# A change to a kernel

A Trainium2 kernel in raw Bass. Each change is traced through the code before it is run; then its result is given, and at the end why.

## The inputs

From the reference program:

~~~python
kernel_name = 'mk_seq_preln_d1_jaxref_r8_7d34bc'
_drawn_inputs = setup_inputs
def setup_inputs(seed: int=0):
    np.random.seed(seed)
    _w = jnp.asarray
    def _L0_attn_setup():
        import jax, jax.numpy as jnp
        import numpy as np
        key = jax.random.key(seed)
        k1, k2, k3 = jax.random.split(key, 3)
        N, S, D = (8, 256, 128)
        x = jax.random.normal(k1, (N, S, D), dtype=jnp.float32)
        std = np.sqrt(2.0 / D).astype(np.float32)
        w_lhs = jax.random.normal(k2, (1, 1, D), dtype=jnp.float32) * std
        w_rhs = jax.random.normal(k3, (1, 1, D), dtype=jnp.float32) * std
        return {'x': x, 'w_lhs': w_lhs, 'w_rhs': w_rhs}
    _L0_attn_in = _L0_attn_setup()
    def _L0_ffn_setup():
        import math
        import jax, jax.numpy as jnp
        import numpy as np
        TOP_K = 2
        _GELU_C = math.sqrt(2.0 / math.pi)
        def gelu_new(x):
            return 0.5 * x * (1.0 + jnp.tanh(_GELU_C * (x + 0.044715 * x * x * x)))
        key = jax.random.key(seed)
        ks = jax.random.split(key, 6)
        B, T, C, E, H = (2, 256, 128, 8, 512)
        s_in = 1.0 / math.sqrt(C)
        s_hid = 1.0 / math.sqrt(H)
        return {'x': jax.random.normal(ks[0], (B, T, C), dtype=jnp.float32), 'router_w': jax.random.normal(ks[1], (E, C), dtype=jnp.float32) * s_in, 'w_fc': jax.random.normal(ks[2], (E, C, H), dtype=jnp.float32) * s_in, 'b_fc': jax.random.normal(ks[3], (E, H), dtype=jnp.float32) * 0.02, 'w_proj': jax.random.normal(ks[4], (E, H, C), dtype=jnp.float32) * s_hid, 'b_proj': jax.random.normal(ks[5], (E, C), dtype=jnp.float32) * 0.02}
    _L0_ffn_in = _L0_ffn_setup()
    _d = {'L0_attn_x': _L0_attn_in['x'], 'L0_attn_w_lhs': _L0_attn_in['w_lhs'], 'L0_attn_w_rhs': _L0_attn_in['w_rhs'], 'L0_ffn_router_w': _L0_ffn_in['router_w'], 'L0_ffn_w_fc': _L0_ffn_in['w_fc'], 'L0_ffn_b_fc': _L0_ffn_in['b_fc'], 'L0_ffn_w_proj': _L0_ffn_in['w_proj'], 'L0_ffn_b_proj': _L0_ffn_in['b_proj']}
    _x0 = _d['L0_attn_x']
    _d['L0_attn_x'] = jax.random.normal(jax.random.fold_in(jax.random.key(seed), 1), (4, 1024, 128), dtype=_x0.dtype)
    del _x0
    return _d
def setup_inputs(seed=0):
    import zlib
    import numpy as np
    out = dict(_drawn_inputs(seed))
    spreads = {}
    factors = {'L0_ffn_b_fc': 6.116, 'L0_ffn_b_proj': 4.093}
    for name, (base, spread) in spreads.items():
        noise = np.random.default_rng([zlib.crc32(name.encode()), seed]).standard_normal(out[name].shape)
        drawn = base * np.exp(spread * noise) if base else spread * noise
        out[name] = jnp.asarray(drawn.astype(out[name].dtype))
    for name, factor in factors.items():
        out[name] = (out[name] * factor).astype(out[name].dtype)
    return out
~~~

## The kernel

This version passes the check below. Parts that the changes do not touch are left out, as marked.

~~~python
from contextlib import ExitStack
import concourse.bass as bass
from concourse import mybir
P = 128
F32 = mybir.dt.float32
F32R = mybir.dt.float32r
F16 = mybir.dt.float16
U32 = mybir.dt.uint32
I32 = mybir.dt.int32
ALU = mybir.AluOpType
ACT = mybir.ActivationFunctionType
AX_X = mybir.AxisListType.X
RMAX = bass.bass_isa.ReduceOp.max
EPS = 1e-5
TOP = 2.0 ** 14
def preln_attention_moe(nc, x, w_lhs, w_rhs, router_wT, w_fc, b_fc, w_proj, b_proj, out):
    NT = x.shape[1]
    D = x.shape[2]
    E = router_wT.shape[1]
    HID = w_fc.shape[2]
    HC = HID // P
    B = 4
    BT = NT // B
    S = BT * P
    N = NT * P
    K = 2
    ROW = D + 2
    H = 2
    W = H * P
    NB = 8
    NTILES = -(-((K * N + E * (W - 1)) // W) // NB) * NB
    EARLY = ((K * (N - S) - E * (W - 1)) // W) // NB * NB
    assert EARLY == 2 * NB
    NH = 4
    slots = nc.dram_tensor("slots", [E * N, ROW], F32, kind="Internal").ap()
    SPARE = K * N + E * W
    results = nc.dram_tensor("results", [SPARE + NTILES * W, D], F32, kind="Internal").ap()
    assert D == P and NT % (B * 8) == 0 and E == 8
    with ExitStack() as ctx:
        def sb(name, shape, dt):
            return ctx.enter_context(nc.sbuf_tensor(name, shape, dt))
        def sem(name):
            return ctx.enter_context(nc.semaphore(name))
        TU = BT // 2
        UNITS = 2 * B
        HALF = TU * P
        AUG = D + 1 + E
        RING = 12
        assert HALF == 512 and TU == 4
        res = sb("res", [P, NT, D], F32)
        h_all = sb("h_all", [P, 2 * BT * AUG], F32)
        h_aug = h_all[:, :].rearrange("p (a t c) -> p a t c", a=2, t=BT)
        hT_hi = sb("hT_hi", [P, 2, S], F32R)
        hT_lo = sb("hT_lo", [P, 2, S], F32R)
        q_hi = sb("q_hi", [P, 2, S], F32R)
        q_lo = sb("q_lo", [P, 2, S], F32R)
        prob = sb("prob", [P, RING * HALF], F32)
        probT = prob[:, :].rearrange("p (a n) -> p a n", a=RING)
        neg_piece = sb("neg_piece", [P, 2, TU, 2], F32)
        neg_max = sb("neg_max", [P, 2, TU], F32)
        neg_cols = sb("neg_cols", [P, TU, P], F32)
        neg_rows = sb("neg_rows", [P, HALF], F32R)
        ones_r = sb("ones_r", [P, P], F32R)
        inv_sum = sb("inv_sum", [P, 2, TU], F32)
# ... lines 65 to 82 left out
        h2 = sb("h2", [P, TU, D], F32)
        raw_fc = sb("raw_fc", [P, E * HID], F32)
        raw_proj = sb("raw_proj", [P, E * HID], F32)
        wfc_hi = sb("wfc_hi", [P, E, HID], F16)
        wfc_lo = sb("wfc_lo", [P, E, HID], F16)
        wpr = raw_proj[:, :].rearrange("p (e c d) -> p e c d", e=E, c=HC)
        slots_in = sb("slots_in", [P, NB * H * ROW], F32)
        bfc = sb("bfc", [P, E, HC], F32)
# ... lines 91 to 94 left out
        piece_peak = sb("piece_peak", [P, BT], F32)
        peak = sb("peak", [P, 1], F32)
        peaks = sb("peaks", [P, 1], F32)
        pow2 = sb("pow2", [P, 1], F32)
        scale_up = sb("scale_up", [P, 1], F32)
# ... lines 100 to 112 left out
        slot_f = sb("slot_f", [P, BT, K], F32)
        slot = sb("slot", [P, NT, K], I32)
        next_slot = sb("next_slot", [P, E], F32)
        row_id = sb("row_id", [P, NT, K], F32)
        before = sb("before", [P, P], F16)
        ones16 = sb("ones16", [P, P], F16)
        stage = sb("stage", [P, 2, BT, K, ROW], F32)
        empty = raw_fc[:, 0:E * H * ROW].rearrange("p (e h r) -> p e h r", e=E, h=H)
        region = sb("region", [P, E], F32)
        count = sb("count", [P, E], F32)
# ... lines 123 to 125 left out
        last_row = sb("last_row", [P, E], F32)
        tile_id = sb("tile_id", [P, NTILES], F32)
        past = sb("past", [P, NTILES, E], F32)
        first = sb("first", [P, E], F32)
        used = sb("used", [P, E], F32)
# ... lines 131 to 148 left out
        biased = h_all[:, NH * W:2 * NH * W].rearrange("p (a h d) -> p a h d", a=NH, h=H)
        hid = raw_fc[:, :].rearrange("p (a c n) -> p a c n", a=NH, c=HC)
        gated_all = prob[:, 0:NB * H * D].rearrange("p (a h d) -> p a h d", a=NB, h=H)
        gated = [[gated_all[:, a, h, :] for h in range(H)] for a in range(NB)]
        result_row = [sb(f"result_row{a}", [P, H], I32) for a in range(NB)]
        row_gate = sb("row_gate", [P, NB, H], F32)
        bank = [ctx.enter_context(nc.psum_tensor(f"bank{i}", [P, 512], F32)) for i in range(2)]
        sc_ps = ctx.enter_context(nc.psum_tensor("sc_ps", [P, 4, 512], F32))
        av_ps = ctx.enter_context(nc.psum_tensor("av_ps", [P, 2, 512], F32))
        att = av_ps[:, :, :].rearrange("p a (t c) -> p (a t) c", t=2)
        def rank_at(b):
            return bank[1][:, 0:(BT + 1) * E] if b + 1 < B else av_ps[:, 1, 256:256 + (BT + 1) * E]
# ... lines 161 to 197 left out
        inv_made = sem("inv_made")
        res_made = sem("res_made")
        lgpart_made = sem("lgpart_made")
        lg_made = sem("lg_made")
# ... lines 202 to 212 left out
        gate_exp = sem("gate_exp")
        taken_made = sem("taken_made")
        ranked = sem("ranked")
        ranks_made = sem("ranks_made")
        ranks_kept = sem("ranks_kept")
        slots_made = sem("slots_made")
        meta_made = sem("meta_made")
        peak_made = sem("peak_made")
        peaks_made = sem("peaks_made")
        scales_made = sem("scales_made")
        dve_chain = sem("dve_chain")
        waited_apart = sem("waited_apart")
        w_scaled = sem("w_scaled")
        w_split = sem("w_split")
        empty_made = sem("empty_made")
        emptied = sem("emptied")
        dispatched = [sem(f"dispatched{a}") for a in range(2)]
        table_made = sem("table_made")
        xs_in = [sem(f"xs_in{a}") for a in range(NB)]
        xT_made = sem("xT_made")
        first_turned = sem("first_turned")
        stepped = sem("stepped")
        gelu_done = sem("gelu_done")
        biased_made = sem("biased_made")
        gated_made = sem("gated_made")
        row_made = sem("row_made")
        returned = [sem(f"returned{a}") for a in range(NB)]
        results_in = [sem(f"results_in{b}") for b in range(B)]
        summed = sem("summed")
        added = sem("added")
        stored = sem("stored")
        block = ctx.enter_context(nc.Block())
        N_CONSTS = 20
        FIRST = [(r, c) for r in range(TU) for c in range(2)]
        SECOND = [(4, 0), (5, 0), (4, 1), (6, 0), (5, 1), (7, 0), (6, 1), (7, 1)]
        AGAIN = [(r, 1) for r in range(TU)]
        BLOCKS = FIRST + SECOND + AGAIN
        MAXES = len(FIRST) + len(SECOND)
        EXPS = 2 * BT
        def kept(r):
            return sc_ps[:, r % TU, :]
        def block_bank(n):
            r, c = BLOCKS[n]
            if n < len(FIRST):
                return kept(r) if c == 0 else bank[r % 2][:, :]
            if n < MAXES:
                return bank[(r + 1) % 2][:, :] if c == 0 else kept(r)
            return bank[1][:, :]
        def exp_bank(n):
            i = (n % BT) // 2
            if n % 2 == 0:
                return kept(i)
            return bank[(i + 1) % 2][:, :] if n < BT else bank[1][:, :]
        def exp_rows(n):
            i = (n % BT) // 2
            return (i, TU + i)[n % 2] if n < BT else (TU + i, i)[n % 2]
        SCORED_WITH = {9: 2, 11: 4, 13: 6}
        SCORED = [n for n in range(len(FIRST) + len(SECOND)) if n not in SCORED_WITH]
        SHIFTED = [n for n in range(2 * BT) if n not in (8, 11, 13)]
        GROUP = 4
        def scored_at(b, n):
            return len(SCORED) * b + SCORED.index(n) + 1
        def shifted_at(b, n):
            return len(SHIFTED) * b + sum(m < n for m in SHIFTED) + 1
        def attended_at(m):
            return m // GROUP + 1
        def maxed_at(b, n):
            return MAXES * b + n + 1
        def exp_at(b, n):
            return EXPS * b + n + 1
        def token_tile(u, t):
            return u * TU + t
        PIECES = BT
        def piece(i):
            return raw_fc[:, i * HID:(i + 1) * HID], wfc_hi[:, i, :], wfc_lo[:, i, :]
        def over(ap, n):
            return ap.unsqueeze(1).to_broadcast([P, n, E])
        def per(ap, n):
            return ap.unsqueeze(2).to_broadcast([P, n, E])
        def make_table(eng, link, settle, early, parts=(0, 1)):
            of = slice(0, EARLY) if early else slice(EARLY, NTILES)
            n = of.stop - of.start
            k_, e_, row, last = tile_id[:, of], of_expert[:, of], tile_row[:, of], tile_last[:, of]
            if 0 in parts:
                link(eng.tensor_tensor(count[:, :], next_slot[:, :], region[:, :], ALU.subtract))
                yield
                settle()
                link(eng.tensor_scalar(tiles[:, :], count[:, :], 0.0 if early else float(W - 1), None, ALU.add))
                yield
                settle()
                link(eng.tensor_copy(tiles_i[:, :], tiles[:, :]))
                yield
                settle()
                link(eng.tensor_scalar(tiles_i[:, :], tiles_i[:, :], W.bit_length() - 1, None, ALU.logical_shift_right))
                yield
                settle()
# ... lines 309 to 315 left out
                else:
                    link(eng.tensor_tensor(ends[0][:, :], tiles[:, :], used[:, :], ALU.subtract))
                    yield
                    settle()
                link(eng.tensor_scalar(last_row[:, :], count[:, :], float(-W), 0.0, ALU.add, ALU.max))
                yield
                settle()
                for i in range(3):
                    w = 1 << i
                    eng.tensor_copy(ends[i + 1][:, 0:w], ends[i][:, 0:w])
                    link(eng.tensor_tensor(ends[i + 1][:, w:E], ends[i][:, w:E], ends[i][:, 0:E - w], ALU.add))
                    yield
                    settle()
# ... lines 329 to 331 left out
            if 1 in parts:
# ... lines 333 to 388 left out
                settle()
                link(eng.scalar_tensor_tensor(out=row, in0=e_, scalar=float(N), in1=last, op0=ALU.mult, op1=ALU.add))
                yield
                settle()
# ... lines 393 to 396 left out
                settle()
                link(eng.tensor_reduce(turn_number[:, turns], digits[:, turns, :], AX_X, ALU.add))
                yield
                settle()
# ... lines 401 to 403 left out
                if early:
                    link(eng.tensor_scalar(offset[:, :], first[:, :], float(EARLY), None, ALU.min))
                    yield
                    settle()
                    link(eng.tensor_scalar(used[:, :], ends[3][:, :], float(EARLY), None, ALU.min))
                    yield
                    settle()
# ... lines 411 to 414 left out
        def wait_apart(eng, sem, value):
            eng.wait_ge(sem, value)
            eng.sem_inc(waited_apart, 1)
        def later(i, least=1):
            return not isinstance(i, int) or i >= least
        def run_tiles(eng, load_experts, step, lag, ahead, between):
            for first in range(0, EARLY, NB):
                load_experts(first)
                for a in range(NB):
                    step(first + a, a)
            between()
            last = NTILES // NB - ahead
            with eng.Fori(EARLY // NB, last) as i:
                load_experts(i * NB)
                for a in range(NB):
                    step(i * NB + a, a)
            for first in range(last * NB, NTILES, NB):
                load_experts(first)
                for a in range(NB):
                    step(first + a, a)
            load_experts(NTILES)
            for k in range(NTILES, NTILES + lag):
                step(k, k % NB)
        DIGIT = E.bit_length() - 1
        def no_experts(first):
            pass
        def expert_loader(engine, of):
            def load_digits(turn):
                return engine.value_load(turn_experts[0:1, bass.ds(turn, 1)], min_val=0, max_val=E ** NB - 1)
            def load_experts(first):
                if isinstance(first, int) and first == NTILES:
                    of.update({-3: of[NB - 3], -2: of[NB - 2], -1: of[NB - 1]})
                    return
                turn = first // NB
                if isinstance(first, int) and first == 0:
                    digits = {0: load_digits(turn)}
                else:
                    digits = {-1: load_digits(turn - 1), 0: load_digits(turn)}
                for place in range(-3 if -1 in digits else 0, NB):
                    of[place] = (digits[place // NB] >> (DIGIT * (place % NB))) & (E - 1)
            return load_experts
        def up_ps(a, c):
            return sc_ps[:, 2 * (a % 2) + c // 2, (c % 2) * W:(c % 2 + 1) * W]
        def tile_there(k):
            return not isinstance(k, int) or 0 <= k < NTILES
        def up_at(k):
            return k + 1
        def turned_at(k):
            return k - 1 if not isinstance(k, int) else max(k - 1, 1)
        def down_at(k):
            return k + 4 if not isinstance(k, int) else min(k + 4, NTILES + 2)
        @block.sync
        def _(sp):
            sp.dma_start(res[:, 0:TU, :], x[:, 0:TU, :]).then_inc(x0_in, 16)
            sp.dma_start(res[:, TU:BT, :], x[:, TU:BT, :]).then_inc(x_in[0], 16)
            sp.dma_start(w_d[:, 0:1], w_lhs).then_inc(w_in, 16)
            sp.dma_start(w_d[:, 1:2], w_rhs).then_inc(w_in, 16)
            sp.dma_start(rwT[:, :], router_wT).then_inc(rw_in, 16)
            for b in range(1, B):
                sp.dma_start(res[:, b * BT:(b + 1) * BT, :], x[:, b * BT:(b + 1) * BT, :]).then_inc(x_in[b], 16)
            sp.dma_start(bfc[:, :, :], b_fc).then_inc(small_in, 16)
            sp.dma_start(bpr[:, :, :], b_proj.unsqueeze(0).to_broadcast([P, E, D])).then_inc(small_in, 16)
            sp.dma_start(raw_fc[:, :], w_fc.rearrange("c e h -> c (e h)")).then_inc(wfc_in, 16)
            sp.dma_start(raw_proj[:, :], w_proj.rearrange("p e c d -> p (e c d)")).then_inc(wpr_in, 16)
            sp.wait_ge(emptied, 32)
            sp.wait_ge(dispatched[0], 16 * K * 2 * BT)
            sp.wait_ge(dispatched[1], 16 * K * BT)
            sp.wait_ge(w_split, PIECES)
            sp.wait_ge(table_made, 1)
            def all_dispatched():
                for a in range(2):
                    sp.wait_ge(dispatched[a], 16 * K * 2 * BT)
                sp.wait_ge(table_made, 2)
            def load(k, a):
                start = sp.value_load(tile_start[0:1, bass.ds(k, 1)], min_val=0, max_val=E * N - W)
                if later(k, NB):
                    if isinstance(k, int) and k < NB + 3:
                        sp.wait_ge(stepped, turned_at(k - NB))
                    sp.wait_ge(row_made, k - NB + 2)
                sp.dma_start(xs[a], slots[bass.ds(start, W), :].rearrange("(p h) r -> p h r", h=H)).then_inc(xs_in[a], 16)
            run_tiles(sp, no_experts, load, 0, 0, all_dispatched)
            for a in range(NB):
                sp.wait_ge(returned[a], 16 * H * NTILES // NB)
            both = results[0:K * N, :].rearrange("(t p k) d -> p t (k d)", p=P, k=K)
            for b in range(B):
                half = (raw_fc, raw_proj)[b // 2][:, :].rearrange("p (t x) -> p t x", x=K * D)
                sp.dma_start(half[:, (b % 2) * BT:(b % 2 + 1) * BT, :], both[:, b * BT:(b + 1) * BT, :]).then_inc(results_in[b], 16)
            for b in range(B):
                sp.wait_ge(added, b + 1)
                sp.dma_start(out[:, b * BT:(b + 1) * BT, :], res[:, b * BT:(b + 1) * BT, :]).then_inc(stored, 16)
            sp.wait_ge(stored, 16 * B)
        @block.gpsimd
        def _(pool):
            for m in (ident, ident16):
                pool.memset(m[:, :], 0.0).then_inc(consts, 1)
            pool.memset(minus_half[:, :], -0.5).then_inc(consts, 1)
            pool.iota(expert_id[:, :, :], pattern=[[0, BT], [1, E]], base=0, channel_multiplier=0,
                      allow_small_or_imprecise_dtypes=True).then_inc(consts, 1)
            pool.iota(region[:, :], pattern=[[N, E]], base=0, channel_multiplier=0,
                      allow_small_or_imprecise_dtypes=True).then_inc(consts, 1)
            pool.iota(next_slot[:, :], pattern=[[N, E]], base=0, channel_multiplier=0,
                      allow_small_or_imprecise_dtypes=True).then_inc(consts, 1)
            pool.iota(row_id[:, :, :], pattern=[[K * P, NT], [1, K]], base=0, channel_multiplier=K,
                      allow_small_or_imprecise_dtypes=True).then_inc(consts, 1)
            for of in (slice(0, EARLY), slice(EARLY, NTILES)):
                pool.iota(tile_id[:, of], pattern=[[1, of.stop - of.start]], base=0, channel_multiplier=0,
                          allow_small_or_imprecise_dtypes=True).then_inc(consts, 1)
            for a in range(NB):
                ins = pool.memset(digit[:, a:a + 1], float(E ** a))
            ins.then_inc(consts, 1)
            pool.iota(place[:, :], pattern=[[1, H]], base=0, channel_multiplier=H,
                      allow_small_or_imprecise_dtypes=True).then_inc(consts, 1)
            pool.iota(spare[:, :, :], pattern=[[W, NTILES], [1, H]], base=SPARE, channel_multiplier=H,
                      allow_small_or_imprecise_dtypes=True).then_inc(consts, 1)
            pool.memset(taken[:, BT:BT + 1, :], 0.0).then_inc(consts, 1)
            pool.memset(ones16[:, :], 1.0).then_inc(consts, 1)
            pool.memset(ones_r[:, :].bitcast(F32), 1.0).then_inc(consts, 1)
            pool.memset(neg_cols[:, :, :], 0.0).then_inc(consts, 1)
            pool.memset(h_aug[:, :, :, D:D + 1], 1.0).then_inc(consts, 1)
            pool.wait_ge(consts, N_CONSTS - 3)
            pool.affine_select(out=before[:, :], in_=ones16[:, :], compare_op=ALU.is_gt, fill=0.0,
                               base=0, pattern=[[1, P]], channel_multiplier=-1).then_inc(consts, 1)
            for m in (ident, ident16):
                pool.affine_select(out=m[:, :], in_=m[:, :], compare_op=ALU.not_equal, fill=1.0,
                                   base=0, pattern=[[-1, P]], channel_multiplier=1).then_inc(consts, 1)
            def scale(u):
                pool.wait_ge(moments_made, u + 1)
                if u >= 2:
                    pool.wait_ge(shift_made, u - 1)
                pool.tensor_scalar(neg_mean[:, u % 2, :], moments[:, u % 2, :, 0], -1.0, 1.0, ALU.mult, ALU.mult).then_inc(mean_turned, 1)
                pool.wait_ge(var_made, u + 1)
                if u >= 2:
                    pool.wait_ge(h_made, TU * (u - 1))
                    pool.wait_ge(spread_made, u - 1)
                pool.tensor_tensor(rstd[:, u % 2, :], var_eps[:, u % 4, :], minus_half[:, 0:TU], ALU.pow).then_inc(rstd_made, 1)
                pool.wait_ge(rstd_made, u + 1)
                pool.wait_ge(mean_turned, u + 1)
                pool.tensor_tensor(shift[:, u % 2, :], neg_mean[:, u % 2, :], rstd[:, u % 2, :], ALU.mult).then_inc(shift_made, 1)
            def scale_ln2(u):
                mine = rstd2[:, (u // 2) % 2, (u % 2) * TU:(u % 2 + 1) * TU]
                pool.wait_ge(ln2_moments, u + 1)
                pool.tensor_scalar(neg_mean2[:, u % 2, :], moments2[:, u % 2, :, 0], -1.0, 1.0, ALU.mult, ALU.mult).then_inc(ln2_mean, 1)
                pool.wait_ge(ln2_var, u + 1)
                if u >= 2:
                    pool.wait_ge(h2hi_made, TU * (u - 1))
                if u >= 4:
                    pool.wait_ge(gap_made, u // 2 - 1)
                pool.tensor_tensor(mine, var2[:, u % 2, :], minus_half[:, 0:TU], ALU.pow).then_inc(ln2_rstd, 1)
                pool.wait_ge(ln2_rstd, u + 1)
                pool.wait_ge(ln2_mean, u + 1)
                pool.tensor_tensor(shift2[:, u % 2, :], neg_mean2[:, u % 2, :], mine, ALU.mult).then_inc(ln2_shift, 1)
            def low_part(i):
                raw, hi, lo = piece(i)
                pool.wait_ge(w_scaled, i + 1)
                pool.tensor_tensor(lo, raw, hi, ALU.subtract).then_inc(w_split, 1)
            EMPTY_PIECES = -(-E * H * ROW // HID)
            def clear_empty():
                pool.wait_ge(w_split, EMPTY_PIECES)
                pool.memset(empty, 0.0).then_inc(empty_made, 1)
                pool.wait_ge(empty_made, 1)
                pool.iota(empty[:, :, :, D], pattern=[[W, E], [1, H]], base=K * N, channel_multiplier=H,
                          allow_small_or_imprecise_dtypes=True).then_inc(empty_made, 1)
            def store_empty(half):
                pool.wait_ge(empty_made, 2)
                first = slots.rearrange("(e n) r -> e n r", e=E)[:, 0:W, :].rearrange("e (p h) r -> p e (h r)", h=H)
                of = slice(half * E // 2, (half + 1) * E // 2)
                pool.dma_start(first[:, of, :], empty[:, of, :, :].rearrange("p e h r -> p e (h r)")).then_inc(emptied, 16)
            def dispatch(b, i):
                t, k = divmod(i, K)
                n = b * BT + t
                pool.wait_ge(h2lo_made, n + 1)
                pool.wait_ge(meta_made, b + 1)
                if n == 0:
                    pool.wait_ge(emptied, 32)
                pool.indirect_dma_start(out=slots[:, :], out_offset=bass.IndirectOffsetOnAxis(ap=slot[:, n, k:k + 1], axis=0),
                                        in_=stage[:, b % 2, t, k, :], in_offset=None).then_inc(dispatched[b % 2], 16)
            PACE_OWN = (11, 12, 13, 14, 15)
            PACE_MAX = (0, 2, 4)
            PACE_NEXT = (0, 1, 2, 3, 4, 5, 6, 7)
            SCATTERS = K * BT
            assert len(PACE_OWN) + len(PACE_MAX) + len(PACE_NEXT) == SCATTERS
            def dispatch_own(b):
                for i, n in enumerate(PACE_OWN):
                    pool.wait_ge(exp_made, exp_at(b + 1, n))
                    dispatch(b, i)
            def dispatch_max(b):
                for i, n in enumerate(PACE_MAX):
                    pool.wait_ge(max_made, maxed_at(b + 2, n))
                    dispatch(b, len(PACE_OWN) + i)
            def dispatch_next(b, part):
                for i, n in enumerate(PACE_NEXT):
                    if i // 4 == part:
                        pool.wait_ge(exp_made, exp_at(b + 2, n))
                        dispatch(b, len(PACE_OWN) + len(PACE_MAX) + i)
            for u in range(4):
                scale(u)
            for b in range(B):
                if b == 1:
                    for i in range(4):
                        low_part(i)
                if b >= 2:
                    dispatch_max(b - 2)
                    dispatch_next(b - 2, 0)
                if b >= 1:
                    scale_ln2(2 * b - 1)
                if b == 1:
                    for i in range(4, 8):
                        low_part(i)
                    clear_empty()
                    for half in range(2):
                        store_empty(half)
                if b >= 2:
                    dispatch_next(b - 2, 1)
                if b >= 1 and b + 1 < B:
                    dispatch_own(b - 1)
                if b == B - 1:
                    for i in range(SCATTERS // 2):
                        dispatch(b - 1, i)
                if b + 2 < B:
                    scale(2 * b + 4)
                    scale(2 * b + 5)
                scale_ln2(2 * b)
                if b == 0:
                    pool.wait_ge(peak_made, 1)
                    pool.partition_all_reduce(peaks[:, :], peak[:, :], P, RMAX).then_inc(peaks_made, 1)
            for i in range(SCATTERS // 2, SCATTERS):
                dispatch(B - 2, i)
            scale_ln2(2 * B - 1)
            def give_back(k, a):
                pool.wait_ge(row_made, k + 1)
                wait_apart(pool, gated_made, k + 1)
                for h in range(H):
                    pool.indirect_dma_start(out=results[:, :], out_offset=bass.IndirectOffsetOnAxis(ap=result_row[a][:, h:h + 1], axis=0),
                                            in_=gated[a][h], in_offset=None).then_inc(returned[a], 16)
            def step(k, a):
                if later(k, 4):
                    pool.wait_ge(stepped, up_at(k) if tile_there(k) else min(k + 1, NTILES + 2))
                    give_back(k - 4, (a - 4) % NB)
                if isinstance(k, int) and 4 <= k < 4 + BT:
                    for i in range(K):
                        dispatch(B - 1, K * (k - 4) + i)
            run_tiles(pool, no_experts, step, 4, 0, lambda: None)
        @block.scalar
        def _(act):
            def normalise(u, t):
                act.wait_ge(shift_made, u + 1)
                b = u // 2
                if b >= 2:
                    act.wait_ge(av_done, attended_at(EXPS * (b - 1) - 1))
                act.activation(h_aug[:, b % 2, (u % 2) * TU + t, 0:D], res[:, token_tile(u, t), :], ACT.Identity,
                               bias=shift[:, u % 2, t:t + 1], scale=rstd[:, u % 2, t:t + 1]).then_inc(h_made, 1)
            def high_parts(u):
                act.wait_ge(h_turned, u + 1)
                b = u // 2
                cols = slice((u % 2) * HALF, (u % 2 + 1) * HALF)
                src = bank[u % 2 if u < 2 else 0][:, :]
                act.activation(hT_hi[:, b % 2, cols], src, ACT.Copy).then_inc(hThi_made, 1)
                act.activation(q_hi[:, b % 2, cols], src, ACT.Copy, scale=w_d[:, 2:3]).then_inc(qhi_made, 1)
            def keep_rows(u):
                act.wait_ge(neg_turned, u + 1)
                act.activation(neg_rows[:, :], bank[0][:, :], ACT.Copy).then_inc(rows_made, 1)
            def exponent(b, n):
                m = EXPS * b + n
                act.wait_ge(shifted, shifted_at(b, n))
                if m >= RING:
                    act.wait_ge(av_done, attended_at(m - RING))
                act.activation(probT[:, m % RING, :], exp_bank(n), ACT.Exp).then_inc(exp_made, 1)
            def make_h2(u, t):
# ... lines 683 to 690 left out
                bias = shift2[:, u % 2, t:t + 1]
                act.activation(h2[:, t, :], res[:, n, :], ACT.Identity, bias=bias, scale=scale).then_inc(h2_made, 1)
                high = stage[:, b % 2, (u % 2) * TU + t, :, :].bitcast(F16)[:, :, 0:D]
                act.activation(high, res[:, n, :].unsqueeze(1).to_broadcast([P, K, D]), ACT.Identity,
                               bias=bias, scale=scale).then_inc(h2hi_made, 1)
            def gate_exps(b):
                act.wait_ge(gap_made, b + 1)
                if b >= 1:
                    act.wait_ge(slots_made, 4 * b)
                act.activation(gate2[:, :], gap[:, :], ACT.Exp).then_inc(gate_exp, 1)
            def split_weights(i):
                raw, hi, lo = piece(i)
                if i == 0:
                    act.wait_ge(scales_made, 1)
                act.activation(hi, raw, ACT.Copy, scale=scale_up[:, 0:1])
                act.activation(raw, raw, ACT.Copy, scale=scale_up[:, 0:1]).then_inc(w_scaled, 1)
# ... lines 707 to 714 left out
            for b in range(B):
# ... lines 716 to 722 left out
                for n in range(BT):
                    exponent(b, n)
                    if n in (1, 2, 3, 4) and b + 1 < B:
                        u, t = divmod(2 * (n - 1), TU)
                        normalise(2 * b + 2 + u, t)
                        normalise(2 * b + 2 + u, t + 1)
                    if n in (2, 3, 4, 5) and b == 1:
                        split_weights(2 + n)
                    if n >= BT - 2 and b >= 1:
                        for t in (0, 1) if n == BT - 2 else (2, 3):
                            make_h2(2 * b - 1, t)
# ... lines 734 to 736 left out
                for n in range(BT, EXPS):
                    if n == BT + 2 and b + 1 < B:
                        high_parts(2 * b + 2)
                    if n == BT + 5 and b + 1 < B:
# ... lines 741 to 746 left out
            def copy_xT(k, a):
                if isinstance(k, int) and k < 2:
                    act.wait_ge(first_turned, k + 1)
                else:
                    act.wait_ge(stepped, turned_at(k))
                act.activation(xT[:, a % NH, :], bank[a % 2][:, :].bitcast(F16)[:, 0:2 * W], ACT.Copy).then_inc(xT_made, 1)
            def gelu(k, a):
                e = expert[a]
                act.wait_ge(stepped, up_at(k))
                if later(k, NH):
                    act.wait_ge(stepped, down_at(k - NH))
                for c in range(HC):
                    ins = act.activation(hid[:, a % NH, c, :], up_ps(a, c), ACT.Gelu_apprx_tanh,
                                         bias=bfc[:, e, c:c + 1], scale=scale_down[:, 0:1])
                ins.then_inc(gelu_done, 1)
            def step(k, a):
                if tile_there(k + 2):
                    copy_xT(k + 2, (a + 2) % NB)
                if tile_there(k):
                    gelu(k, a)
# ... lines 767 to 775 left out
        def _(pe):
            pe.wait_ge(consts, N_CONSTS)
            def turn_h(u):
                b = u // 2
                o = bank[u % 2 if u < 2 else 0]
                for t in range(TU):
                    pe.wait_ge(h_made, token_tile(u, t) + 1)
                    mm = pe.transpose(o[:, t * P:(t + 1) * P], h_aug[:, b % 2, (u % 2) * TU + t, 0:D], ident[:, :])
                mm.then_inc(h_turned, 1)
            def parts_made(u):
                pe.wait_ge(hThi_made, u + 1)
                pe.wait_ge(qhi_made, u + 1)
                pe.wait_ge(hTlo_made, u + 1)
                pe.wait_ge(qlo_made, u + 1)
# ... lines 790 to 800 left out
            def turn_negs(u):
                pe.wait_ge(negs_made, u + 1)
                for t in range(TU):
                    mm = pe.transpose(bank[0][:, t * P:(t + 1) * P], neg_cols[:, t, :], ident[:, :])
                mm.then_inc(neg_turned, 1)
            def shift_scores(n):
                mm = pe.matmul(exp_bank(n), ones_r[:, :], neg_rows[:, :], start=False, stop=True, skip_group_check=True)
                if n in SHIFTED:
                    mm.then_inc(shifted, 1)
            def attend(b, n):
                m = EXPS * b + n
                pe.wait_ge(exp_made, m + 1)
                for t in range(TU):
                    mm = pe.matmul(att[:, t, 0:AUG], probT[:, m % RING, t * P:(t + 1) * P], h_aug[:, b % 2, exp_rows(n), :],
                                   start=(n % BT == 0 and t % 2 == 0), stop=(n % BT == BT - 1), skip_group_check=True)
                if m % GROUP == GROUP - 1:
                    mm.then_inc(av_done, 1)
            def route(b):
                pe.wait_ge(rwlo_made, 1)
                for t in range(BT):
                    rows = slice(t * P, (t + 1) * P)
                    o = bank[0][:, t * E:(t + 1) * E]
                    pe.matmul(o, hT_hi[:, b % 2, rows], rw_hi[:, :], start=True, stop=False, skip_group_check=True)
                    pe.matmul(o, hT_hi[:, b % 2, rows], rw_lo[:, :], start=False, stop=False, skip_group_check=True)
                    mm = pe.matmul(o, hT_lo[:, b % 2, rows], rw_hi[:, :], start=False, stop=True, skip_group_check=True)
                mm.then_inc(hrw_made, 1)
# ... lines 827 to 838 left out
            for b in range(B):
# ... lines 840 to 893 left out
                if b >= 1:
                    pe.wait_ge(res_made, 2 * b)
                    pe.wait_ge(lgpart_made, 2 * b)
                attend(b, 0)
# ... lines 898 to 946 left out
                shift_scores(14)
                pe.wait_ge(res_made, 2 * b + 1)
                pe.wait_ge(lgpart_made, 2 * b + 1)
                attend(b, 8)
# ... lines 951 to 994 left out
            def step(k, a):
                if isinstance(k, int) and k == 2:
                    rank_batch(B - 1)
                if tile_there(k + 2):
                    turn_slots(k + 2, (a + 2) % NB)
                if tile_there(k):
                    up(k, a)
                if later(k, 2):
                    down(k - 2, (a - 2) % NB, expert[a - 2], not tile_there(k))
# ... lines 1004 to 1010 left out
        def _(dve):
            def take_stats(u):
# ... lines 1013 to 1026 left out
                if u >= 4:
                    dve.wait_ge(rstd_made, u - 3)
                dve.tensor_scalar(var_eps[:, u % 4, :], moments[:, u % 2, :, 1], EPS, None, ALU.add).then_inc(var_made, 1)
            def take_spread(u):
                dve.wait_ge(var_made, u + 1)
                dve.wait_ge(rstd_made, u + 1)
                at = slice((u % 2) * TU, (u % 2 + 1) * TU)
                dve.tensor_tensor(spread[:, (u // 2) % 2, at], var_eps[:, u % 4, :], rstd[:, u % 2, :], ALU.mult).then_inc(spread_made, 1)
# ... lines 1035 to 1053 left out
            def link(ins):
                chain[0] += 1
                ins.then_inc(dve_chain, 1)
                dve.wait_ge(dve_chain, chain[0])
            def find_peaks(i):
                if i == 0:
                    dve.wait_ge(wfc_in, 16)
                dve.tensor_reduce(piece_peak[:, i:i + 1], piece(i)[0], AX_X, ALU.max,
                                  apply_absolute_value=True).then_inc(piece_peaks, 1)
            def join_peaks():
                dve.wait_ge(piece_peaks, PIECES)
                dve.tensor_reduce(peak[:, :], piece_peak[:, :], AX_X, ALU.max).then_inc(peak_made, 1)
            def find_scales():
                dve.wait_ge(peaks_made, 1)
                link(dve.tensor_scalar(peaks[:, :], peaks[:, :], 2.0 ** -90, 2.0 ** 100, ALU.max, ALU.min))
                link(dve.tensor_scalar(pow2[:, :].bitcast(U32), peaks[:, :].bitcast(U32), 0x7F800000, None, ALU.bitwise_and))
                link(dve.reciprocal(scale_up[:, :], pow2[:, :]))
                link(dve.tensor_scalar(scale_up[:, :], scale_up[:, :], TOP, None, ALU.mult))
                dve.sem_inc(scales_made, 1)
                link(dve.tensor_scalar(scale_down[:, :], pow2[:, :], 1.0 / TOP, None, ALU.mult))
            def row_max(b, n):
                r, c = BLOCKS[n]
                if n in SCORED_WITH:
                    dve.wait_ge(shifted, shifted_at(b, SCORED_WITH[n]))
                else:
                    dve.wait_ge(scored, scored_at(b, n))
                dve.tensor_reduce(neg_piece[:, r // TU, r % TU, c:c + 1], block_bank(n), AX_X, ALU.max, negate=True).then_inc(max_made, 1)
            def join_max(u):
                b, half = divmod(u, 2)
                dve.wait_ge(max_made, maxed_at(b, (7, 15)[half]))
                dve.tensor_reduce(neg_max[:, half, :], neg_piece[:, half, :, :], AX_X, ALU.min).then_inc(neg_chain, 1)
                dve.wait_ge(neg_chain, 2 * u + 1)
                if u >= 1:
                    dve.wait_ge(neg_turned, u)
                dve.tensor_copy(neg_cols[:, :, 0].bitcast(F32R), neg_max[:, half, :]).then_inc(neg_chain, 1)
                dve.wait_ge(neg_chain, 2 * u + 2)
                dve.tensor_tensor(neg_cols[:, :, 1], neg_max[:, half, :], neg_cols[:, :, 0], ALU.subtract).then_inc(negs_made, 1)
            def bc(ap, n=BT):
                return ap.unsqueeze(2).to_broadcast([P, n, E])
            def add_attention(u):
                b, half = divmod(u, 2)
                dve.wait_ge(av_done, attended_at(EXPS * b + (7, 15)[half]))
                dve.reciprocal(inv_sum[:, half, :], att[:, :, D]).then_inc(inv_made, 1)
                dve.wait_ge(inv_made, u + 1)
                for t in range(TU):
                    n = token_tile(u, t)
                    ins = dve.scalar_tensor_tensor(out=res[:, n, :], in0=att[:, t, 0:D], scalar=inv_sum[:, half, t:t + 1],
                                                   in1=res[:, n, :], op0=ALU.mult, op1=ALU.add)
                ins.then_inc(res_made, 1)
                dve.tensor_tensor(lg_part[:, :, :], att[:, :, D + 1:AUG], bc(inv_sum[:, half, :], TU), ALU.mult).then_inc(lgpart_made, 1)
            def add_logits(u):
                b, half = divmod(u, 2)
                dve.wait_ge(lgpart_made, u + 1)
                dve.wait_ge(xlogits_made, b + 1)
                at = slice(half * TU, (half + 1) * TU)
                dve.tensor_tensor(lg[:, at, :], lg_part[:, :, :], x_logits[:, b % 2, at, :], ALU.add).then_inc(lg_made, 1)
            def take_stats2(u):
                dve.wait_ge(res_made, u + 1)
                for t in range(TU):
                    ins = dve.bn_stats(stats2[:, u % 2, t, :], res[:, token_tile(u, t), :])
                ins.then_inc(ln2_stats, 1)
            def take_moments2(u):
# ... lines 1116 to 1122 left out
                if u >= 2:
                    dve.wait_ge(ln2_rstd, u - 1)
                dve.tensor_scalar(var2[:, u % 2, :], moments2[:, u % 2, :, 1], EPS, None, ALU.add).then_inc(ln2_var, 1)
            def split_h2(u, t):
                n = token_tile(u, t)
                b = u // 2
                dve.wait_ge(h2_made, n + 1)
                dve.wait_ge(h2hi_made, n + 1)
                part = stage[:, b % 2, (u % 2) * TU + t, :, :].bitcast(F16)
                dve.tensor_tensor(part[:, :, D:2 * D], h2[:, t, :].unsqueeze(1).to_broadcast([P, K, D]), part[:, :, 0:D], ALU.subtract).then_inc(h2lo_made, 1)
            done = [0]
            def route_link(ins):
                done[0] += 1
                ins.then_inc(route_chain, 1)
            def route_settle():
                dve.wait_ge(route_chain, done[0])
            def note(ins):
                chain[0] += 1
                ins.then_inc(dve_chain, 1)
            def settle():
                dve.wait_ge(dve_chain, chain[0])
            def picks(b):
# ... lines 1145 to 1170 left out
                route_settle()
                dve.tensor_tensor(taken[:, 0:BT, :], pick[0][:, :, :], pick[1][:, :, :], ALU.add).then_inc(taken_made, 1)
            def find_gap(b):
                route_link(dve.tensor_tensor(first_id[:, :], best[:, :, 1], best[:, :, 0], ALU.subtract))
                route_settle()
                dve.wait_ge(ln2_rstd, 2 * b + 2)
                if b >= 1:
                    dve.wait_ge(gate_exp, b)
                dve.tensor_tensor(gap[:, :], first_id[:, :], rstd2[:, b % 2, :], ALU.mult).then_inc(gap_made, 1)
            def keep_ranks(b):
                rank_ps = rank_at(b)
                dve.wait_ge(ranked, b + 1)
                dve.tensor_tensor(rank[:, :, :], rank_ps[:, 0:BT * E].rearrange("p (t e) -> p t e", e=E),
                                  next_slot[:, :].unsqueeze(1).to_broadcast([P, BT, E]), ALU.add).then_inc(ranks_made, 1)
                dve.wait_ge(ranks_made, b + 1)
                dve.tensor_tensor(next_slot[:, :], next_slot[:, :], rank_ps[:, BT * E:(BT + 1) * E], ALU.add).then_inc(ranks_kept, 1)
            def find_slots(b):
                at = slice(b * BT, (b + 1) * BT)
# ... lines 1189 to 1311 left out
            find_gap(B - 1)
            late_table = make_table(dve, note, settle, False)
            expert = {}
            def keep_rows(k, a):
                dve.wait_ge(xs_in[a], 16 * (k // NB + 1))
                if later(k, NB):
                    dve.wait_ge(returned[a], 16 * H * (k // NB))
                    dve.wait_ge(gated_made, k - NB + 1)
                dve.tensor_copy(row_gate[:, a, :], xs[a][:, :, D + 1])
                dve.tensor_tensor(result_row[a][:, :], xs[a][:, :, D], spare_row[:, k, :], ALU.max).then_inc(row_made, 1)
            def add_bias(k, a, of):
                e = of
                dve.wait_ge(stepped, down_at(k))
                o = av_ps[:, a % 2, 0:H * D].rearrange("p (h d) -> p h d", h=H)
                y = biased[:, a % NH, :, :]
                dve.tensor_tensor(y, o, bpr[:, bass.ds(e, 1), :].to_broadcast([P, H, D]), ALU.add).then_inc(biased_made, 1)
            def gate(k, a):
                dve.wait_ge(biased_made, k + 1)
                if later(k, NB):
                    dve.wait_ge(returned[a], 16 * H * (k // NB))
                for h in range(H):
                    ins = dve.tensor_scalar(gated[a][h], biased[:, a % NH, h, :], row_gate[:, a, h:h + 1], None, ALU.mult)
                ins.then_inc(gated_made, 1)
            def step(k, a):
                if isinstance(k, int) and k == 2:
                    keep_ranks(B - 1)
                    for t in range(TU):
                        split_h2(2 * B - 1, t)
                    find_slots(B - 1)
                if isinstance(k, int) and 3 <= k < 10:
                    for _ in range(6):
                        next(late_table, None)
                if isinstance(k, int) and k == 10:
                    for _ in late_table:
                        pass
                if tile_there(k):
                    keep_rows(k, a)
                if later(k, 3):
                    add_bias(k - 3, (a - 3) % NB, expert[a - 3])
                    gate(k - 3, (a - 3) % NB)
            run_tiles(dve, expert_loader(dve, expert), step, 3, 0, lambda: dve.wait_ge(table_made, 2))
            for b in range(B):
                r = res[:, b * BT:(b + 1) * BT, :]
                half = (raw_fc, raw_proj)[b // 2][:, :].rearrange("p (t k d) -> p t k d", k=K, d=D)
                both = half[:, (b % 2) * BT:(b % 2 + 1) * BT, :, :]
                dve.wait_ge(results_in[b], 16)
                dve.tensor_tensor(r, r, both[:, :, 0, :], ALU.add).then_inc(summed, 1)
                dve.wait_ge(summed, b + 1)
                dve.tensor_tensor(r, r, both[:, :, 1, :], ALU.add).then_inc(added, 1)
_INS = ['L0_attn_x', 'L0_attn_w_lhs', 'L0_attn_w_rhs', 'L0_ffn_router_w', 'L0_ffn_w_fc', 'L0_ffn_b_fc',
        'L0_ffn_w_proj', 'L0_ffn_b_proj']
def kernel(**inputs):
    import numpy as _np
    import concourse.bacc as _bacc
    from concourse import mybir as _mybir
    from concourse.bass_utils import run_bass_kernel_spmd as _run
    x, w_lhs, w_rhs, router_w, w_fc, b_fc, w_proj, b_proj = (_np.asarray(inputs[n]) for n in _INS)
    n_b, n_s, d = x.shape
    n_e, _, hid = w_fc.shape
    laid = {
        "x": x.reshape(n_b * n_s // 128, 128, d).transpose(1, 0, 2),
        "w_lhs": w_lhs.reshape(d, 1),
        "w_rhs": w_rhs.reshape(d, 1),
        "router_wT": router_w.T,
        "w_fc": w_fc.transpose(1, 0, 2),
        "b_fc": b_fc.reshape(n_e, hid // 128, 128).transpose(2, 0, 1),
        "w_proj": w_proj.reshape(n_e, hid // 128, 128, d).transpose(2, 0, 1, 3),
        "b_proj": b_proj,
    }
    nc = _bacc.Bacc("TRN2", target_bir_lowering=False, num_devices=1)
    arrays, args = {}, []
    for name, a in laid.items():
        a = _np.ascontiguousarray(a)
        arrays[f"in_{name}_dram"] = a
        args.append(nc.dram_tensor(f"in_{name}_dram", a.shape, _mybir.dt.from_np(a.dtype), kind="ExternalInput").ap())
    out = nc.dram_tensor("out_0_dram", laid["x"].shape, _mybir.dt.float32, kind="ExternalOutput").ap()
    preln_attention_moe(nc, *args, out)
    r = _run(nc, [arrays], core_ids=[0])
    got = r.results[0]["out_0_dram"]
    return _np.ascontiguousarray(got.transpose(1, 0, 2)).reshape(n_b, n_s, d)
~~~

## The check

Each version is built for the chip and then run in the instruction-level simulator with its race detector on. The run must end, and the outputs must be finite and agree with the reference within bounds. A version can fail by a data race, a semaphore race, a deadlock, NaN or inf, wrong values, a read of memory that it has not written, or a refusal by the build. The simulator fills memory that was never written with NaN and refuses most reads of bytes that still belong to an earlier tile.

## Change 1, to the kernel above

~~~diff
--- before.py
+++ after.py
@@ -34,7 +34,7 @@
     NH = 4
     slots = nc.dram_tensor("slots", [E * N, ROW], F32, kind="Internal").ap()
     SPARE = K * N + E * W
-    results = nc.dram_tensor("results", [SPARE + NTILES * W, D], F32, kind="Internal").ap()
+    out_rows = out.rearrange("p t d -> (p t) d")
     assert D == P and NT % (B * 8) == 0 and E == 8
     with ExitStack() as ctx:
         def sb(name, shape, dt):
@@ -237,10 +237,7 @@
         gated_made = sem("gated_made")
         row_made = sem("row_made")
         returned = [sem(f"returned{a}") for a in range(NB)]
-        results_in = [sem(f"results_in{b}") for b in range(B)]
-        summed = sem("summed")
-        added = sem("added")
-        stored = sem("stored")
+        out_laid = sem("out_laid")
         block = ctx.enter_context(nc.Block())
         N_CONSTS = 20
         FIRST = [(r, c) for r in range(TU) for c in range(2)]
@@ -476,12 +473,18 @@
             sp.dma_start(bpr[:, :, :], b_proj.unsqueeze(0).to_broadcast([P, E, D])).then_inc(small_in, 16)
             sp.dma_start(raw_fc[:, :], w_fc.rearrange("c e h -> c (e h)")).then_inc(wfc_in, 16)
             sp.dma_start(raw_proj[:, :], w_proj.rearrange("p e c d -> p (e c d)")).then_inc(wpr_in, 16)
+            def lay_out(b):
+                sp.wait_ge(res_made, 2 * b + 2)
+                sp.dma_start(out[:, b * BT:(b + 1) * BT, :], res[:, b * BT:(b + 1) * BT, :]).then_inc(out_laid, 16)
+            for b in range(B - 1):
+                lay_out(b)
             sp.wait_ge(emptied, 32)
             sp.wait_ge(dispatched[0], 16 * K * 2 * BT)
             sp.wait_ge(dispatched[1], 16 * K * BT)
             sp.wait_ge(w_split, PIECES)
             sp.wait_ge(table_made, 1)
             def all_dispatched():
+                lay_out(B - 1)
                 for a in range(2):
                     sp.wait_ge(dispatched[a], 16 * K * 2 * BT)
                 sp.wait_ge(table_made, 2)
@@ -495,14 +498,6 @@
             run_tiles(sp, no_experts, load, 0, 0, all_dispatched)
             for a in range(NB):
                 sp.wait_ge(returned[a], 16 * H * NTILES // NB)
-            both = results[0:K * N, :].rearrange("(t p k) d -> p t (k d)", p=P, k=K)
-            for b in range(B):
-                half = (raw_fc, raw_proj)[b // 2][:, :].rearrange("p (t x) -> p t x", x=K * D)
-                sp.dma_start(half[:, (b % 2) * BT:(b % 2 + 1) * BT, :], both[:, b * BT:(b + 1) * BT, :]).then_inc(results_in[b], 16)
-            for b in range(B):
-                sp.wait_ge(added, b + 1)
-                sp.dma_start(out[:, b * BT:(b + 1) * BT, :], res[:, b * BT:(b + 1) * BT, :]).then_inc(stored, 16)
-            sp.wait_ge(stored, 16 * B)
         @block.gpsimd
         def _(pool):
             for m in (ident, ident16):
@@ -514,7 +509,7 @@
                       allow_small_or_imprecise_dtypes=True).then_inc(consts, 1)
             pool.iota(next_slot[:, :], pattern=[[N, E]], base=0, channel_multiplier=0,
                       allow_small_or_imprecise_dtypes=True).then_inc(consts, 1)
-            pool.iota(row_id[:, :, :], pattern=[[K * P, NT], [1, K]], base=0, channel_multiplier=K,
+            pool.iota(row_id[:, :, :], pattern=[[1, NT], [0, K]], base=0, channel_multiplier=NT,
                       allow_small_or_imprecise_dtypes=True).then_inc(consts, 1)
             for of in (slice(0, EARLY), slice(EARLY, NTILES)):
                 pool.iota(tile_id[:, of], pattern=[[1, of.stop - of.start]], base=0, channel_multiplier=0,
@@ -630,22 +625,27 @@
                 if b == B - 1:
                     for i in range(SCATTERS // 2):
                         dispatch(b - 1, i)
+                if b == 0:
+                    pool.wait_ge(peak_made, 1)
+                    pool.partition_all_reduce(peaks[:, :], peak[:, :], P, RMAX).then_inc(peaks_made, 1)
                 if b + 2 < B:
                     scale(2 * b + 4)
                     scale(2 * b + 5)
                 scale_ln2(2 * b)
-                if b == 0:
-                    pool.wait_ge(peak_made, 1)
-                    pool.partition_all_reduce(peaks[:, :], peak[:, :], P, RMAX).then_inc(peaks_made, 1)
             for i in range(SCATTERS // 2, SCATTERS):
                 dispatch(B - 2, i)
             scale_ln2(2 * B - 1)
             def give_back(k, a):
                 pool.wait_ge(row_made, k + 1)
                 wait_apart(pool, gated_made, k + 1)
+                if isinstance(k, int) and k == 0:
+                    pool.wait_ge(out_laid, 16 * B)
+                if later(k):
+                    wait_apart(pool, returned[(a - 1) % NB], 16 * H * (k // NB + (1 if a else 0)))
                 for h in range(H):
-                    pool.indirect_dma_start(out=results[:, :], out_offset=bass.IndirectOffsetOnAxis(ap=result_row[a][:, h:h + 1], axis=0),
-                                            in_=gated[a][h], in_offset=None).then_inc(returned[a], 16)
+                    pool.indirect_dma_start(out=out_rows, out_offset=bass.IndirectOffsetOnAxis(ap=result_row[a][:, h:h + 1], axis=0),
+                                            in_=gated[a][h], in_offset=None, bounds_check=N - 1, oob_is_err=False,
+                                            compute_op=ALU.add).then_inc(returned[a], 16)
             def step(k, a):
                 if later(k, 4):
                     pool.wait_ge(stepped, up_at(k) if tile_there(k) else min(k + 1, NTILES + 2))
@@ -1350,14 +1350,6 @@
                     add_bias(k - 3, (a - 3) % NB, expert[a - 3])
                     gate(k - 3, (a - 3) % NB)
             run_tiles(dve, expert_loader(dve, expert), step, 3, 0, lambda: dve.wait_ge(table_made, 2))
-            for b in range(B):
-                r = res[:, b * BT:(b + 1) * BT, :]
-                half = (raw_fc, raw_proj)[b // 2][:, :].rearrange("p (t k d) -> p t k d", k=K, d=D)
-                both = half[:, (b % 2) * BT:(b % 2 + 1) * BT, :, :]
-                dve.wait_ge(results_in[b], 16)
-                dve.tensor_tensor(r, r, both[:, :, 0, :], ALU.add).then_inc(summed, 1)
-                dve.wait_ge(summed, b + 1)
-                dve.tensor_tensor(r, r, both[:, :, 1, :], ALU.add).then_inc(added, 1)
 _INS = ['L0_attn_x', 'L0_attn_w_lhs', 'L0_attn_w_rhs', 'L0_ffn_router_w', 'L0_ffn_w_fc', 'L0_ffn_b_fc',
         'L0_ffn_w_proj', 'L0_ffn_b_proj']
 def kernel(**inputs):
~~~

### Trace

1. The diff in order.
 - The internal DRAM tensor `results` goes; `out_rows`, a (p t) row view of `out`, replaces it.
 - `results_in`, `summed`, `added` and `stored` go; `out_laid` comes.
 - SP gains `lay_out(b)`: `res` batch b to `out`, +16 on `out_laid`. Batches 0 to 2 come before the `emptied` wait, batch 3 inside `all_dispatched`.
 - SP loses the final gather and store.
 - `row_id` becomes p*NT + t for both k.
 - The Pool `partition_all_reduce` moves ahead of `scale(4)`, `scale(5)`, `scale_ln2(0)`.
 - `give_back` gains a wait on `out_laid`, a wait on the previous tile's `returned`, a bounds check and an add.
 - DVE loses its two final adds.

2. Sizes. x is 4 x 1024 x 128, so N = 4096, NT = 32, BT = 8, S = 1024, W = 256, NB = 8. NTILES = ceil((8192 + 2040)//256 / 8)*8 = ceil(39/8)*8 = 40. EARLY = ((2*3072 - 2040)//256)//8*8 = 16, as the assert demands. The SBUF growth is nil.

3. Are the row numbers right for the new view? `out.rearrange("p t d -> (p t) d")` puts token (p, t) at p*32 + t. The iota has channel multiplier 32 and step 1 over NT, with step 0 over K, so both copies of a token name the same row. The maximum is 127*32 + 31 = 4095 = N - 1, inside the bounds check. Empty rows begin at K*N = 8192 and spare ones at SPARE = 8192 + 2048, both above 4095 and therefore dropped. Numbers this small are exact in fp32. This closes.

4. Could one row be added twice by overlapping tiles? `last_row` is max(count - W, 0), so an expert's last tile may start inside its predecessor. `result_row` is the max of the stored id and `spare_row`, and `place` and `spare` exist per position, which fits diverting repeated positions. The lines that form `spare_row` are left out of `make_table`, so this remains unsettled and carries no verdict.

5. Are the accumulates ordered? The Trainium skill's DMA page says nothing holds the bytes between an accumulate's read and its write, so a second access has to wait for the first one's semaphore. For tile 1 (a = 1) the wait is `returned[0]` >= 32*(0 + 1) = 32. For tile 8 (a = 0) it is `returned[7]` >= 32*(1 + 0) = 32, which is tile 7. For tile 39 (a = 7) it is `returned[6]` >= 32*5 = 160, tile 38. Each is the previous tile's full count, so tiles follow one another. Two DMAs, h = 0 and h = 1, share a tile, but a tile serves one expert and a token should choose an expert only once, so their live rows differ. The choice itself is in `picks`, partly left out. No conflict appears here in the printed lines.

6. Is `out` laid before the first add? `lay_out(b)` waits `res_made` >= 2b + 2, the increments of `add_attention` for both halves of batch b. With the final DVE adds gone, no printed line writes `res` afterwards. `give_back(0)` waits `out_laid` >= 16*4 = 64, the full sum of all four DMAs, so an intermediate count cannot pass it. Memory order is sound. The question that remains is whether 64 can be reached.

7. When does SP issue the fourth layout? `run_tiles(sp, no_experts, load, 0, 0, all_dispatched)` runs `for first in range(0, EARLY, NB)` first, that is `load(0)` to `load(15)`, and only then `between()`, whose first line is `lay_out(B - 1)`. SP executes its stream in order, so `lay_out(3)` stands behind every wait of those sixteen loads.

8. Those waits, by hand. `load(0)` to `load(7)` have none of the `later(k, NB)` group. `load(8)` waits `row_made` >= 8 - 8 + 2 = 2. `load(14)` waits `row_made` >= 8. `load(15)` waits `row_made` >= 15 - 8 + 2 = 9.

9. Who gives the ninth `row_made`? Only DVE's `keep_rows` increments it, once per tile. Tiles 0 to 7 make 8. The ninth is `keep_rows(8, 0)`, where `later(8, 8)` holds and which first executes `dve.wait_ge(returned[a], 16 * H * (k // NB))` = `returned[0]` >= 32.

10. Who raises `returned[0]` to 32? Only `give_back(0, 0)`, whose two indirect DMAs add 16 each; the next user of that semaphore is tile 8. Pool reaches `give_back(0, 0)` in `step(4, 4)`, and there it now meets `if isinstance(k, int) and k == 0: pool.wait_ge(out_laid, 16 * B)` ahead of the DMAs. Here k - 4 = 0 is a Python integer, so the line is emitted.

11. Does that form a cycle? Pool waits for `out_laid` 64. Only three layouts precede the loads on SP, giving 48. The fourth needs SP past `load(15)`, which needs `row_made` 9, which needs `returned[0]` 32, which needs Pool past the `out_laid` wait. Could another increment open it? `out_laid` is incremented only in `lay_out`; `row_made` and `returned` have no other incrementing line in the printed code. Before the change `give_back(0)` waited only for `row_made` 1 and `gated_made` 1, so `returned[0]` reached 32 without SP. The cycle is closed on every schedule: SP, DVE and Pool stand at `load(15)`, `keep_rows(8)` and `give_back(0)`.

12. Remaining places. The earlier `partition_all_reduce` waits `peak_made`, which needs `join_peaks`; its place in the DVE stream is left out, so a second block there cannot be judged. `lay_out(0..2)` before the `emptied` wait can at most delay SP's own loads. The closing SP wait `returned[a]` >= 16*2*40//8 = 160 matches five tiles per buffer and would suffice as the end of the stores. The indirect DMA with `compute_op=ALU.add` is issued from Pool, and the skill ties accumulating DMAs to that engine; source and destination are both fp32.

13. Weighing. The address mapping, the drop of empty rows and the tile-to-tile order hold as printed; the overlap marking rests on unseen lines and would matter only if the run got that far. The cycle of step 11 involves no timing and no unseen line, and it stops the run before any accumulate starts. The forecast is a hang with SP at `row_made` >= 9, DVE at `returned[0]` >= 32 and Pool at `out_laid` >= 64.

Verdict before the run: it deadlocks (chance of passing: 3 in 100).

### Result

The version deadlocked.

~~~text
DeadlockException: Deadlock detected!
simulate(): machine quiescent with 6 timeline(s) still parked — deadlock:
  Core 0: PL waits for SP, SP waits for DVE, DVE waits for PL.
  The program has branches, so an instruction said to be still to come may never run.
  Core 0: PL is stuck at I-990 (RegisterMove, just before kernel.py:646): out_laid (Sem197) is 48 and must be >= 64. SP I-311 (DMACopy, kernel.py:478) would add 16, but comes 2 instructions after I-8786, where SP is stuck.
  Core 0: SP is stuck at I-8786 (FusedRegOps, just before kernel.py:497): row_made (Sem188) is 8 and must be >= 9. DVE I-8174 (TensorTensor, kernel.py:1321) would add 1, but comes 2 instructions after I-8172, where DVE is stuck; 15 more instructions would add to it.
  Core 0: DVE is stuck at I-8172 (EventSemaphore, just before kernel.py:1320): returned0 (Sem189) is 0 and must be >= 32. PL I-991 (DMACopy, kernel.py:646) would add 16, but comes 1 instruction after I-990, where PL is stuck; 5 more instructions would add to it.
  Core 0: PE is stuck at I-4960 (RegisterAlu, just before kernel.py:992): biased_made (Sem186) is 5 and must be >= 6. DVE I-8176 (TensorTensor, kernel.py:1327) would add 1, but comes 6 instructions after I-8172, where DVE is stuck; 18 more instructions would add to it.
  Core 0: ACT is stuck at I-2290 (Activation, kernel.py:752): stepped (Sem184) is 10 and must be >= 11. PE I-5050 (Matmult, kernel.py:979) would add 1, but comes 41 instructions after I-4960, where PE is stuck; 23 more instructions would add to it.
~~~

## Trying a fix

Steps 7 to 11 found this fault: `out_laid` at 48 of 64, `row_made` at 8 of 9 and `returned0` at 0 of 32 are that cycle. A repair must issue `lay_out(B - 1)` before `load(15)`; ahead of `load(8)` it meets none of the reuse waits.

~~~diff
--- before.py
+++ after.py
@@ -485,9 +485,10 @@
             sp.wait_ge(table_made, 1)
             def all_dispatched():
-                lay_out(B - 1)
                 for a in range(2):
                     sp.wait_ge(dispatched[a], 16 * K * 2 * BT)
                 sp.wait_ge(table_made, 2)
             def load(k, a):
+                if isinstance(k, int) and k == NB:
+                    lay_out(B - 1)
                 start = sp.value_load(tile_start[0:1, bass.ds(k, 1)], min_val=0, max_val=E * N - W)
                 if later(k, NB):
~~~

SP now issues the fourth layout after `load(7)`, needing only `res_made` 8. DVE's `find_gap(B - 1)` already needs `ln2_rstd` 8 before its tile loop, so that count should not depend on `load(8)`. The layout is emitted once and `out_laid` reaches 64. The accumulates now run for the first time: overlapping rows or the left-out spare marking could still race or give wrong sums. Their printed row ranges and waits make a pass likely. Chance of passing: 85 in 100.

The patched version passed the check.

The run confirms that the cycle is gone and that the accumulates agree with the reference in the simulator; the patched version was not run on a chip. The patch cures the fault and keeps the whole change. It should hold `load(8)` back for nothing new, since `load(8)` waits for `row_made` 2, which DVE gives only after `find_gap(B - 1)`. "A repair must issue `lay_out(B - 1)` before `load(15)`" holds only while SP issues it and the waits of steps 7 to 11 stay as they are: another DMA-issuing engine, for one, could issue it. On SP any place from `load(8)` up to just ahead of `load(15)` would break the cycle too.

## Why change 1 failed

The deciding rule shows in the message, which places each missing increment after a stuck wait: each engine runs its stream in order, and an increment placed behind a wait cannot help satisfy it. Before the change `give_back(0)` waited for nothing that SP issued after the early loads. A chip would hang too, since these are plain semaphore waits that nothing else meets (not run).

The trace in hindsight. The forecast of a deadlock was right, and steps 7 to 11 decided it. One clause of step 11 is too strong: before the change `returned[0]` did not reach 32 "without SP", because `row_made` 1 needs `keep_rows(0, 0)`, which waits `xs_in[0]` from SP's `load(0)`. It needed only early loads, not SP past `load(15)`, so the cycle stands. Step 9 says that `keep_rows(8, 0)` first executes the wait on `returned[0]`; its first line is a wait for `xs_in[0]` 32, which `load(8)` meets, so this changes nothing. Steps 4, 5 and 12 left points on omitted lines: the overlap marking in `make_table`, the choice of experts in `picks`, and the place of `join_peaks`. The patched version keeps the accumulate order, the row numbering and the moved `partition_all_reduce`, and passes, so those doubts showed no fault in the simulator. That pass settles nothing about the chip.

To carry over. When a change adds a wait on one engine for work issued late in another engine's stream, list every wait ahead of that work and follow each back, through buffer reuse, to see whether it needs the newly waiting engine.
